# A change to a kernel

A Trainium2 kernel in Tile for eight cores. Each change is traced through the code before it is run; then its result is given, and at the end why.

## The inputs

From the reference program:

~~~python
kernel_name = 'mk_vit_tower_d1_tok_img1024_r4_658b71'
~~~

The reference program's inputs, by name, type and shape, before any split over the cores:

~~~text
x: bfloat16 [32, 3, 64, 64]
L0_tok_W: bfloat16 [256, 768]
L0_tok_b: bfloat16 [256]
L0_attn_w_q: bfloat16 [256, 1024]
L0_attn_w_k: bfloat16 [256, 1024]
L0_attn_w_v: bfloat16 [256, 1024]
L0_attn_w_u: bfloat16 [1024, 256]
L0_attn_b_u: bfloat16 [256]
L0_ffn_router_weight: bfloat16 [32, 256]
L0_ffn_e_score_bias: bfloat16 [32]
L0_ffn_gate_up_proj: bfloat16 [32, 256, 256]
L0_ffn_down_proj: bfloat16 [32, 256, 128]
L0_ffn_shared_gate_w: bfloat16 [256, 256]
L0_ffn_shared_up_w: bfloat16 [256, 256]
L0_ffn_shared_down_w: bfloat16 [256, 256]
~~~

## The kernel

This version passes the check below.

~~~python
import concourse.bass as bass
from concourse import mybir
BF = mybir.dt.bfloat16
FH = mybir.dt.float16
F32 = mybir.dt.float32
I32 = mybir.dt.int32
ALU = mybir.AluOpType
ACT = mybir.ActivationFunctionType
AX = mybir.AxisListType
ENG = mybir.EngineType
GROUPS = [list(range(8))]
LN64 = 4.1588830833596715
def input_shard_spec():
    c = ("core_a", "core_b", "hbm")
    return {
        "x": (c, None, None, None),
        "L0_ffn_gate_up_proj": (c, None, None),
        "L0_ffn_down_proj": (c, None, None),
    }
def kernel(tc, ins, outs):
    nc = tc.nc
    out = outs[0]
    vcopy, scopy = nc.vector.tensor_copy, nc.scalar.copy
    with (
        tc.sbuf_pool(name="sb", bufs=1) as sb,
        tc.psum_pool(name="ps", bufs=6) as psp,
        tc.psum_pool(name="fp", bufs=1) as fpp,
        tc.psum_pool(name="wp", bufs=1) as wpp,
        tc.manual_schedule(engines={ENG.PE, ENG.Activation, ENG.DVE, ENG.SP, ENG.Pool}),
    ):
        def tile(shape, dt, name):
            return sb.tile(shape, dt, name=name)
        def ps(shape, dt=F32):
            return psp.tile(shape, dt, name="mm", tag="mm")
        def tp(shape, dt=BF):
            return psp.tile(shape, dt, name="tps", tag="mm")
        x_sb = tile([48, 4, 256], BF, "x_sb")
        nc.sync.dma_start(out=x_sb[:], in_=ins["x"][:, :, :, :].rearrange("b c (n r) w -> (c n) b (r w)", r=4))
        w_sb = tile([128, 2, 768], BF, "w_sb")
        wsrc = ins["L0_tok_W"][:, :].rearrange("(j p) f -> p j f", p=128)
        nc.scalar.dma_start(out=w_sb[:, 0], in_=wsrc[:, 0])
        nc.sync.dma_start(out=w_sb[:, 1], in_=wsrc[:, 1])
        b_sb = tile([1, 256], BF, "b_sb")
        nc.scalar.dma_start(out=b_sb[:], in_=ins["L0_tok_b"][:].unsqueeze(0))
        bu_sb = tile([1, 256], BF, "bu_sb")
        nc.scalar.dma_start(out=bu_sb[:], in_=ins["L0_attn_b_u"][:].unsqueeze(0))
        wqkv = {n: tile([128, 2, 1024], BF, "w" + n) for n in ("q", "k", "v")}
        wu = tile([128, 8, 256], BF, "wu")
        def load_w(n):
            nc.sync.dma_start(out=wqkv[n][:], in_=ins["L0_attn_w_" + n][:, :].rearrange("(j p) f -> p j f", p=128))
        load_w("q")
        load_w("k")
        nc.sync.dma_start(out=wu[:], in_=ins["L0_attn_w_u"][:, :].rearrange("(j p) f -> p j f", p=128))
        load_w("v")
        gu = tile([128, 8, 256], BF, "gu")
        nc.sync.dma_start(out=gu[:], in_=ins["L0_ffn_gate_up_proj"][:, :, :].rearrange("e (j p) h -> p (e j) h", p=128))
        r_sb = tile([32, 256], BF, "r_sb")
        nc.sync.dma_start(out=r_sb[:], in_=ins["L0_ffn_router_weight"][:, :])
        sh = {}
        for n in ("gate", "up", "down"):
            t = tile([128, 2, 256], BF, "sh_" + n)
            nc.sync.dma_start(out=t[:], in_=ins[f"L0_ffn_shared_{n}_w"][:, :].rearrange("(j p) f -> p j f", p=128))
            sh[n] = t
        dn = tile([128, 8, 128], BF, "dn")
        nc.sync.dma_start(out=dn[:], in_=ins["L0_ffn_down_proj"][:, :, :].rearrange("e (j p) i -> p (e j) i", p=128))
        eb_sb = tile([64, 32], BF, "eb_sb")
        nc.sync.dma_start(out=eb_sb[:], in_=ins["L0_ffn_e_score_bias"][:].partition_broadcast(64))
        nc.scalar.preload_act_table_set("natural_log_exp_and_others")
        zt = tile([128, 256], BF, "zt")
        nc.vector.memset(zt[:], 0.0)
        wps = wpp.tile([128, 256], F32, name="wps")
        def warm(n):
            for _ in range(n):
                nc.tensor.matmul(wps[:, 0:128], lhsT=zt[:, 0:128], rhs=zt[:, 0:128], start=True, stop=True)
        warm(18)
        ident = tile([128, 128], BF, "ident")
        nc.gpsimd.memset(ident[:], 1.0)
        nc.gpsimd.affine_select(out=ident[:], in_=ident[:], compare_op=ALU.is_equal, fill=0.0, base=0,
                                pattern=[[-1, 128]], channel_multiplier=1)
        qi = tile([128, 16], I32, "qi")
        ki = tile([128, 16], I32, "ki")
        nc.gpsimd.iota(qi[:], pattern=[[0, 16]], base=0, channel_multiplier=1)
        nc.gpsimd.iota(ki[:], pattern=[[1, 16]], base=0, channel_multiplier=0)
        own = tile([128, 4, 64], BF, "own")
        nc.gpsimd.memset(own[:], 1.0)
        nc.gpsimd.affine_select(out=own[:], in_=own[:], compare_op=ALU.is_ge, fill=0.0, base=0,
                                pattern=[[128, 4], [-8, 64]], channel_multiplier=1)
        nc.gpsimd.affine_select(out=own[:], in_=own[:], compare_op=ALU.is_ge, fill=0.0, base=7,
                                pattern=[[-128, 4], [8, 64]], channel_multiplier=-1)
        pblk = tile([128, 8, 64], FH, "pblk")
        nc.gpsimd.memset(pblk[:], 0.0)
        onesh = tile([128, 128], FH, "onesh")
        nc.vector.memset(onesh[:], 1.0 / 256.0)
        onesb = tile([128, 128], BF, "onesb")
        nc.vector.memset(onesb[:], 1.0 / 256.0)
        eps = tile([128, 1], F32, "eps")
        nc.vector.memset(eps[:], 1e-5)
        ln64 = tile([128, 1], F32, "ln64")
        nc.vector.memset(ln64[:], -LN64)
        ones1 = tile([1, 64], BF, "ones1")
        nc.vector.memset(ones1[:], 1.0)
        qblk = tile([128, 8, 4, 2, 16], FH, "qblk")
        nc.vector.memset(qblk[:], 0.0)
        identh = tile([128, 128], FH, "identh")
        vcopy(identh[:], ident[:])
        nc.vector.tensor_single_scalar(qi[:], qi[:], 15, op=ALU.bitwise_and)
        mask = tile([128, 16], BF, "mask")
        nc.vector.tensor_tensor(out=mask[:], in0=ki[:], in1=qi[:], op=ALU.is_gt)
        nc.vector.tensor_scalar_mul(mask[:], mask[:], -1.0e30)
        pid = nc.vector.partition_id()
        selc = tile([32, 4], BF, "selc")
        vcopy(selc[:], ident[0:32, bass.ds(pid * 4, 4)])
        sel = tile([32, 4, 128], BF, "sel")
        vcopy(sel[:], selc[:].unsqueeze(2).to_broadcast([32, 4, 128]))
        xps = [tp([128, 4, 4, 48]) for _ in range(2)]
        for u in range(2):
            for r in range(4):
                for b in range(4):
                    nc.tensor.transpose(xps[u][u * 64:u * 64 + 64, b, r, :], x_sb[:, b, r * 64:r * 64 + 64], ident[0:48, 0:48])
        xT = tile([128, 6, 64], BF, "xT")
        for u in range(2):
            sl = slice(u * 64, u * 64 + 64)
            src = xps[u][sl].rearrange("p b (r o) (c n) -> p o r c b n", o=2, c=3)
            dst = xT[sl].rearrange("p (r k) (b n) -> p r k b n", r=2, b=4)
            for h in range(2):
                vcopy(dst[:, h, 2 - 2 * u], src[:, 1 - u, h, 1])
                vcopy(dst[:, h, u:u + 2], src[:, u, h, 0:3:2])
        wT = tile([128, 6, 256], BF, "wT")
        for j in range(2):
            for g in range(2):
                t = tp([128, 3, 128])
                for i in range(3):
                    c = g * 3 + i
                    nc.tensor.transpose(t[:, i, :], w_sb[:, j, c * 128:(c + 1) * 128], ident[:])
                (vcopy if (j, g) == (1, 0) else scopy)(wT[:, g * 3:g * 3 + 3, j * 128:(j + 1) * 128], t[:])
        fin = fpp.tile([64, 256], F32, name="fin")
        nc.tensor.matmul(fin[:], lhsT=ones1[:], rhs=b_sb[:], start=True, stop=False)
        def fin_patch(c0, c1):
            for c in range(c0, c1):
                nc.tensor.matmul(fin[:], lhsT=xT[:, c, :], rhs=wT[:, c, :], start=False, stop=False)
        hT = ps([128, 2, 64])
        for j in range(2):
            nc.tensor.matmul(hT[:, j, :], lhsT=b_sb[:, j * 128:(j + 1) * 128], rhs=ones1[:], start=True, stop=False)
            for c in range(6):
                nc.tensor.matmul(hT[:, j, :], lhsT=wT[:, c, j * 128:(j + 1) * 128], rhs=xT[:, c, :], start=False, stop=c == 5)
        fin_patch(0, 2)
        hT16 = tile([128, 2, 64], FH, "hT16")
        vcopy(hT16[:], hT[:])
        mn = ps([128, 64])
        for k in range(2):
            nc.tensor.matmul(mn[:], lhsT=onesh[:], rhs=hT16[:, k, :], start=k == 0, stop=k == 1)
        xc = tile([128, 2, 64], FH, "xc")
        nc.vector.tensor_tensor(out=xc[:], in0=hT16[:], in1=mn[:].unsqueeze(1).to_broadcast([128, 2, 64]), op=ALU.subtract)
        buc = tile([1, 256], FH, "buc")
        bum = tile([1, 1], F32, "bum")
        nc.vector.tensor_reduce(out=bum[:], in_=bu_sb[:], axis=AX.X, op=ALU.add)
        nc.vector.tensor_scalar_mul(bum[:], bum[:], 1.0 / 256.0)
        nc.vector.tensor_scalar(out=buc[:], in0=bu_sb[:], scalar1=bum[:], scalar2=None, op0=ALU.subtract)
        hT32 = tile([128, 2, 64], F32, "hT32")
        scopy(hT32[:], hT[:])
        sq = tile([128, 2, 64], BF, "sq")
        nc.vector.tensor_tensor(out=sq[:], in0=xc[:], in1=xc[:], op=ALU.mult)
        sqd = tile([128, 2, 4, 2, 16], BF, "sqd")
        xcb = xc[:].rearrange("p k (b q) -> p (k b) q", b=4).unsqueeze(2).to_broadcast([128, 8, 2, 16])
        nc.gpsimd.tensor_tensor(out=sqd[:].rearrange("p k b r q -> p (k b) r q"), in0=xcb, in1=xcb, op=ALU.mult)
        fin_patch(2, 4)
        kT = tile([128, 8, 64], FH, "kT")
        qk = {}
        def proj(n, g):
            dst = ps([128, 4, 64])
            for p in range(4):
                a = g * 4 + p
                for k in range(2):
                    nc.tensor.matmul(dst[:, p, :], lhsT=wqkv[n][:, k, a * 128:(a + 1) * 128], rhs=xc[:, k, :], start=k == 0, stop=k == 1)
            qk[n, g] = dst
        def qevac(g, par, eng):
            sl = slice(par * 64, par * 64 + 64)
            eng(qblk[sl, g * 4:(g + 1) * 4, :, par, :], qk["q", g][sl].rearrange("p a (b q) -> p a b q", b=4))
        proj("q", 0)
        var = ps([128, 64])
        for k in range(2):
            nc.tensor.matmul(var[:], lhsT=onesb[:], rhs=sq[:, k, :], start=k == 0, stop=k == 1)
        proj("q", 1)
        qevac(0, 0, vcopy)
        qevac(0, 1, vcopy)
        rs1 = tile([128, 64], F32, "rs1")
        nc.scalar.activation(out=rs1[:], in_=var[:], func=ACT.Ln, bias=eps[:])
        nc.scalar.activation(out=rs1[:], in_=rs1[:], func=ACT.Exp, scale=-0.5)
        qevac(1, 0, scopy)
        qevac(1, 1, scopy)
        proj("k", 0)
        proj("k", 1)
        for g in range(2):
            nc.vector.tensor_tensor(out=kT[:, g * 4:(g + 1) * 4], in0=qk["k", g][:],
                                    in1=rs1[:].unsqueeze(1).to_broadcast([128, 4, 64]), op=ALU.mult)
        n1 = tile([128, 2, 64], FH, "n1")
        nc.vector.tensor_tensor(out=n1[:], in0=xc[:], in1=rs1[:].unsqueeze(1).to_broadcast([128, 2, 64]), op=ALU.mult)
        sp = ps([128, 8, 16])
        nc.tensor.matmul(sp[:], lhsT=ident[:], rhs=mask[:].unsqueeze(1).to_broadcast([128, 8, 16]), start=True, stop=False)
        vd = ps([128, 1])
        for k in range(2):
            nc.tensor.matmul(vd[:], lhsT=sqd[:, k].rearrange("p b r q -> p (b r q)"), rhs=onesb[:, 0:1], start=k == 0, stop=k == 1)
        fin_patch(4, 6)
        rq = tile([128, 1], F32, "rq")
        nc.scalar.activation(out=rq[:], in_=vd[:], func=ACT.Ln, bias=eps[:])
        nc.scalar.activation(out=rq[:], in_=rq[:], func=ACT.Exp, scale=-0.5, bias=ln64[:])
        warm(2)
        for p in range(8):
            for b in range(4):
                nc.tensor.matmul(sp[32 * b:32 * b + 32, p, :], lhsT=qblk[:, p, b].rearrange("p r q -> p (r q)"),
                                 rhs=kT[:, p, b * 16:(b + 1) * 16], start=False, stop=p == 7)
            if p == 3:
                warm(2)
        wmh = tile([128, 8], FH, "wmh")
        half, w = wu[:, 4:8], 256
        while w > 1:
            w //= 2
            nxt = tile([128, 4, w], F32, f"wsum{w}")
            nc.gpsimd.tensor_tensor(out=nxt[:], in0=half[:, :, 0:w], in1=half[:, :, w:2 * w], op=ALU.add)
            half = nxt
        nc.gpsimd.tensor_scalar_mul(wmh[:, 4:8], half[:].rearrange("p a w -> p (a w)"), 1.0 / 256.0)
        wma = tile([128, 4], F32, "wma")
        wjunk = tile([128, 256], BF, "wjunk")
        def rowsum(p):
            nc.scalar.activation(out=wjunk[:], in_=wu[:, p, :], func=ACT.Copy, accum_out=wma[:, p:p + 1])
        v_sb = tile([64, 1024], FH, "v_sb")
        vps = []
        for hlf in range(2):
            vp = ps([64, 512])
            for k in range(2):
                nc.tensor.matmul(vp[:], lhsT=n1[:, k, :], rhs=wqkv["v"][:, k, hlf * 512:(hlf + 1) * 512], start=k == 0, stop=k == 1)
            vps.append(vp)
        rowsum(0)
        rowsum(1)
        guT = tile([128, 2, 8, 128], BF, "guT")
        dnT = tile([128, 8, 128], BF, "dnT")
        shT = {n: tile([128, 2, 256], BF, "shT_" + n) for n in ("gate", "up", "down")}
        rT = tile([128, 2, 32], BF, "rT")
        def t_router(eng):
            t = tp([128, 2, 32])
            for k in range(2):
                nc.tensor.transpose(t[:, k, :], r_sb[:, k * 128:(k + 1) * 128], ident[0:32, 0:32])
            eng(rT[:], t[:])
        def t_gu(k, hf, eng):
            t = tp([128, 4, 128])
            for i in range(4):
                nc.tensor.transpose(t[:, i, :], gu[:, hf * 4 + i, k * 128:(k + 1) * 128], ident[:])
            eng(guT[:, k, hf * 4:(hf + 1) * 4], t[:])
        def t_dn(hf, eng):
            t = tp([128, 4, 128])
            for i in range(4):
                nc.tensor.transpose(t[:, i, :], dn[:, hf * 4 + i, :], ident[:])
            eng(dnT[:, hf * 4:(hf + 1) * 4], t[:])
        def t_sh(n, eng):
            t = tp([128, 2, 256])
            for k in range(2):
                for j in range(2):
                    nc.tensor.transpose(t[:, k, j * 128:(j + 1) * 128], sh[n][:, j, k * 128:(k + 1) * 128], ident[:])
            eng(shT[n][:], t[:])
        mx = tile([128, 8], F32, "mx")
        nc.vector.tensor_reduce(out=mx[:], in_=sp[:], axis=AX.X, op=ALU.max)
        sc = tile([128, 8, 16], F32, "sc")
        nc.vector.tensor_tensor(out=sc[:], in0=sp[:], in1=mx[:].unsqueeze(2).to_broadcast([128, 8, 16]), op=ALU.subtract)
        xc32 = tile([128, 2, 64], F32, "xc32")
        nc.vector.tensor_tensor(out=xc32[:], in0=hT32[:], in1=mn[:].unsqueeze(1).to_broadcast([128, 2, 64]), op=ALU.subtract)
        ex = tile([128, 8, 16], F32, "ex")
        nc.scalar.activation(out=ex[:], in_=sc[:], func=ACT.Exp, scale=rq[:])
        for hlf in range(2):
            scopy(v_sb[:, hlf * 512:(hlf + 1) * 512], vps[hlf][:])
        warm(14)
        sm = tile([128, 8], F32, "sm")
        nc.vector.tensor_reduce(out=sm[:], in_=ex[:], axis=AX.X, op=ALU.add)
        nc.vector.reciprocal(sm[:], sm[:])
        for b in (3, 0, 1, 2):
            s = slice(32 * b, 32 * b + 32)
            eng = nc.gpsimd if b == 3 else nc.vector
            eng.tensor_tensor(out=pblk[s, :, b * 16:(b + 1) * 16], in0=ex[s],
                              in1=sm[s].unsqueeze(2).to_broadcast([32, 8, 16]), op=ALU.mult)
        pT = tile([64, 8, 128], FH, "pT")
        for g, eng in ((0, vcopy), (1, scopy)):
            t = tp([64, 4, 128], FH)
            for p in range(4):
                nc.tensor.transpose(t[:, p, :], pblk[:, g * 4 + p, :], identh[:])
            eng(pT[:, g * 4:(g + 1) * 4], t[:])
        rowsum(2)
        rowsum(3)
        t_gu(0, 0, vcopy)
        warm(2)
        aT = tile([128, 8, 64], FH, "aT")
        for g, eng in ((0, vcopy), (1, scopy)):
            pv = ps([128, 4, 4, 2, 16])
            for p in range(4):
                a = g * 4 + p
                nc.tensor.matmul(pv[:, p].rearrange("p b r q -> p (b r q)"), lhsT=v_sb[:, a * 128:(a + 1) * 128], rhs=pT[:, a, :], start=True, stop=True)
            for par in range(2):
                s = slice(par * 64, par * 64 + 64)
                eng(aT[s, g * 4:(g + 1) * 4, :].rearrange("p a (b q) -> p a b q", b=4), pv[s, :, :, par, :])
        nc.vector.tensor_scalar_mul(wmh[:, 0:4], wma[:], 1.0 / 256.0)
        t_gu(1, 0, scopy)
        t_router(vcopy)
        t_gu(0, 1, scopy)
        mo = ps([128, 64])
        for p in range(8):
            nc.tensor.matmul(mo[:], lhsT=wmh[:, p:p + 1].to_broadcast([128, 128]), rhs=aT[:, p, :], start=p == 0, stop=p == 7)
        xm = tile([128, 2, 64], F32, "xm")
        nc.vector.tensor_tensor(out=xm[:], in0=xc32[:], in1=mo[:].unsqueeze(1).to_broadcast([128, 2, 64]), op=ALU.subtract)
        oT = ps([128, 2, 64])
        for j in range(2):
            nc.tensor.matmul(oT[:, j, :], lhsT=buc[:, j * 128:(j + 1) * 128], rhs=ones1[:], start=True, stop=False)
            for p in range(8):
                nc.tensor.matmul(oT[:, j, :], lhsT=wu[:, p, j * 128:(j + 1) * 128], rhs=aT[:, p, :], start=False, stop=p == 7)
        h1c = tile([128, 2, 64], F32, "h1c")
        nc.vector.tensor_tensor(out=h1c[:], in0=oT[:], in1=xm[:], op=ALU.add)
        sq2 = tile([128, 2, 64], BF, "sq2")
        nc.vector.tensor_tensor(out=sq2[:], in0=h1c[:], in1=h1c[:], op=ALU.mult)
        nc.tensor.matmul(fin[:], lhsT=ones1[:], rhs=bu_sb[:], start=False, stop=False)
        def fin_attn(p0, p1):
            for p in range(p0, p1):
                nc.tensor.matmul(fin[:], lhsT=aT[:, p, :], rhs=wu[:, p, :], start=False, stop=False)
        fin_attn(0, 3)
        var2 = ps([128, 64])
        for k in range(2):
            nc.tensor.matmul(var2[:], lhsT=onesb[:], rhs=sq2[:, k, :], start=k == 0, stop=k == 1)
        t_sh("gate", vcopy)
        t_gu(1, 1, vcopy)
        fin_attn(3, 6)
        rs2 = tile([128, 64], F32, "rs2")
        nc.scalar.activation(out=rs2[:], in_=var2[:], func=ACT.Ln, bias=eps[:])
        nc.scalar.activation(out=rs2[:], in_=rs2[:], func=ACT.Exp, scale=-0.5)
        n2 = tile([128, 2, 64], FH, "n2")
        nc.vector.tensor_tensor(out=n2[:], in0=h1c[:], in1=rs2[:].unsqueeze(1).to_broadcast([128, 2, 64]), op=ALU.mult)
        every = tile([128, 8, 128], FH, "every")
        comb_all = tile([32, 8, 64], BF, "comb_all")
        with tc.collective(replica_groups=GROUPS, shared_outs=[every[:]], sems=1) as cc:
            (r0,) = cc.sems
            i0 = cc.remote_dma_broadcast_einops(every[:], n2[:].rearrange("p k t -> p (k t)"), remote_sem=r0, repeat="R p f -> S p R f")
            cc.wait_inc(r0, i0, acquire=[every[:]])
        lp = ps([64, 32])
        for k in range(2):
            nc.tensor.matmul(lp[:], lhsT=n2[:, k, :], rhs=rT[:, k, :], start=k == 0, stop=k == 1)
        nmx = tile([64, 1], F32, "nmx")
        nc.vector.tensor_reduce(out=nmx[:], in_=lp[:], axis=AX.X, op=ALU.max, negate=True)
        re = tile([64, 32], F32, "re")
        rsum = tile([64, 1], F32, "rsum")
        nc.scalar.activation(out=re[:], in_=lp[:], func=ACT.Exp, bias=nmx[:], accum_out=rsum[:])
        nc.scalar.preload_act_table_set("silu_and_others")
        fin_attn(6, 8)
        t_sh("up", vcopy)
        warm(6)
        rrec = tile([64, 1], F32, "rrec")
        nc.vector.reciprocal(rrec[:], rsum[:])
        corr = tile([64, 32], F32, "corr")
        nc.vector.scalar_tensor_tensor(out=corr[:], in0=re[:], scalar=rrec[:], in1=eb_sb[:], op0=ALU.mult, op1=ALU.add)
        top = tile([64, 8], F32, "top")
        nc.vector.max(out=top[:], in_=corr[:])
        nc.vector.memset(top[:, 6:8], 3.0e38)
        repl = tile([64, 32], F32, "repl")
        nc.vector.match_replace(out=repl[:], in_to_replace=top[:], in_values=corr[:], imm_value=-3.0e38)
        num = tile([64, 32], F32, "num")
        ssum = tile([64, 1], F32, "ssum")
        nc.vector.scalar_tensor_tensor(out=num[:], in0=repl[:], scalar=-3.0e38, in1=re[:], op0=ALU.is_le, op1=ALU.mult, accum_out=ssum[:])
        den = tile([64, 1], F32, "den")
        nc.vector.tensor_scalar(out=den[:], in0=ssum[:], scalar1=rrec[:], scalar2=1e-12, op0=ALU.mult, op1=ALU.max)
        nc.vector.reciprocal(den[:], den[:])
        comb = tile([64, 32], BF, "comb")
        nc.vector.tensor_scalar(out=comb[:], in0=num[:], scalar1=rrec[:], scalar2=den[:], op0=ALU.mult, op1=ALU.mult)
        ev = every[:].rearrange("p r (k t) -> p k t r", k=2)
        cv = comb_all[:].rearrange("e r t -> e t r")
        def gate_up(e):
            res = []
            for j in range(2):
                dst = ps([128, 512])
                for k in range(2):
                    nc.tensor.matmul(dst[:].rearrange("p (t r) -> p t r", r=8), lhsT=guT[:, k, 2 * e + j, :], rhs=ev[:, k], start=k == 0, stop=k == 1)
                res.append(dst)
            return res
        def act_mul(e, gup):
            sg = tile([128, 512], BF, f"sg{e}")
            nc.scalar.activation(out=sg[:], in_=gup[0][:], func=ACT.Silu)
            t1 = tile([128, 512], BF, f"t1{e}")
            nc.vector.tensor_tensor(out=t1[:], in0=sg[:], in1=gup[1][:], op=ALU.mult)
            return t1
        def weight(e):
            wb = ps([128, 512])
            nc.tensor.matmul(wb[:].rearrange("p (t r) -> p t r", r=8), lhsT=sel[:, e, :], rhs=cv, start=True, stop=True)
            ws = tile([128, 512], BF, f"ws{e}")
            scopy(ws[:], wb[:])
            return ws
        def weigh(e, t1, ws):
            hm = tile([128, 512], BF, f"hm{e}")
            nc.vector.tensor_tensor(out=hm[:], in0=t1[:], in1=ws[:], op=ALU.mult)
            return hm
        def down(e, hm):
            for c in range(4):
                nc.tensor.matmul(d[c // 2][:, c % 2, :], lhsT=hm[:, c * 128:(c + 1) * 128],
                                 rhs=dnT[:, 2 * e:2 * e + 2, :].rearrange("p j h -> p (j h)"), start=e == 0 and c % 2 == 0, stop=e == 3 and c % 2 == 1)
        gup0 = gate_up(0)
        ct = tp([32, 64])
        nc.tensor.transpose(ct[:], comb[:], ident[0:64, 0:64])
        cT = tile([32, 64], BF, "cT")
        vcopy(cT[:], ct[:])
        with tc.collective(replica_groups=GROUPS, shared_outs=[comb_all[:]], sems=1) as cc:
            (r1,) = cc.sems
            i1 = cc.remote_dma_broadcast_einops(comb_all[:], cT[:], remote_sem=r1, repeat="R p f -> S p R f")
            cc.wait_inc(r1, i1, acquire=[comb_all[:]])
        t10 = act_mul(0, gup0)
        gup1 = gate_up(1)
        t11 = act_mul(1, gup1)
        sgu = ps([128, 4, 64])
        for h, w in ((0, shT["gate"]), (1, shT["up"])):
            for j in range(2):
                for k in range(2):
                    nc.tensor.matmul(sgu[:, 2 * h + j, :], lhsT=w[:, k, j * 128:(j + 1) * 128], rhs=n2[:, k, :], start=k == 0, stop=k == 1)
        t_dn(0, scopy)
        ssg = tile([128, 2, 64], F32, "ssg")
        nc.scalar.activation(out=ssg[:], in_=sgu[:, 0:2], func=ACT.Silu)
        shm = tile([128, 2, 64], BF, "shm")
        nc.vector.tensor_tensor(out=shm[:], in0=ssg[:], in1=sgu[:, 2:4], op=ALU.mult)
        gup2 = gate_up(2)
        t_dn(1, scopy)
        w0 = weight(0)
        hm0 = weigh(0, t10, w0)
        t12 = act_mul(2, gup2)
        w1 = weight(1)
        hm1 = weigh(1, t11, w1)
        gup3 = gate_up(3)
        t13 = act_mul(3, gup3)
        w2 = weight(2)
        hm2 = weigh(2, t12, w2)
        d = [ps([128, 2, 256]) for _ in range(2)]
        down(0, hm0)
        down(1, hm1)
        w3 = weight(3)
        hm3 = weigh(3, t13, w3)
        t_sh("down", scopy)
        for j in range(2):
            nc.tensor.matmul(fin[:], lhsT=shm[:, j, :], rhs=shT["down"][:, j, :], start=False, stop=False)
        down(2, hm2)
        down(3, hm3)
        part = tile([128, 4, 256], BF, "part")
        scopy(part[:, 0:2, :], d[0][:])
        vcopy(part[:, 2:4, :], d[1][:])
        recv = tile([128, 4, 256], BF, "recv")
        with tc.collective(replica_groups=GROUPS, shared_outs=[recv[:]], sems=1) as cc:
            (r2,) = cc.sems
            i2 = cc.remote_dma_broadcast_einops(recv[:], part[:], remote_sem=r2, rearrange="R (t S) c h -> S (t R) c h")
            cc.wait_inc(r2, i2, acquire=[recv[:]])
        warm(8)
        for c in range(4):
            nc.tensor.matmul(fin[:], lhsT=own[:, c, :], rhs=recv[:, c, :], start=False, stop=c == 3)
        mine = tile([64, 256], BF, "mine")
        vcopy(mine[:], fin[:])
        fin_all = tile([64, 8, 256], BF, "fin_all")
        with tc.collective(replica_groups=GROUPS, shared_outs=[fin_all[:]], sems=1) as cc:
            (r3,) = cc.sems
            i3 = cc.remote_dma_broadcast_einops(fin_all[:], mine[:], remote_sem=r3, repeat="R p f -> S p R f")
            cc.wait_inc(r3, i3, acquire=[fin_all[:]])
        nc.sync.dma_start(out=out[:, :, :].rearrange("(r b) n h -> (b n) r h", r=8), in_=fin_all[:])
~~~

## The check

Each version is built for the chip and then run in the instruction-level simulator with its race detector on. The run must end, and the outputs must be finite and agree with the reference within bounds. A version can fail by a data race, a semaphore race, a deadlock, NaN or inf, wrong values, a read of memory that it has not written, or a refusal by the build. The simulator fills memory that was never written with NaN and refuses most reads of bytes that still belong to an earlier tile. Tile gives a tile its slot at its first write; tiles of one tag take their slots in the order in which the code first writes them, while other ready work may be reordered; a deadlock over slots is found when the kernel is built.

## Change 1, to the kernel above

~~~diff
--- before.py
+++ after.py
@@ -107,24 +107,21 @@
         mask = tile([128, 16], BF, "mask")
         nc.vector.tensor_tensor(out=mask[:], in0=ki[:], in1=qi[:], op=ALU.is_gt)
         nc.vector.tensor_scalar_mul(mask[:], mask[:], -1.0e30)
-        pid = nc.vector.partition_id()
-        selc = tile([32, 4], BF, "selc")
-        vcopy(selc[:], ident[0:32, bass.ds(pid * 4, 4)])
-        sel = tile([32, 4, 128], BF, "sel")
-        vcopy(sel[:], selc[:].unsqueeze(2).to_broadcast([32, 4, 128]))
-        xps = [tp([128, 4, 4, 48]) for _ in range(2)]
-        for u in range(2):
-            for r in range(4):
-                for b in range(4):
-                    nc.tensor.transpose(xps[u][u * 64:u * 64 + 64, b, r, :], x_sb[:, b, r * 64:r * 64 + 64], ident[0:48, 0:48])
+        xp = tp([128, 4, 2, 48])
+        for r in range(2):
+            for b in range(4):
+                nc.tensor.transpose(xp[:, b, r, :], x_sb[:, b, r * 128:r * 128 + 128], ident[0:48, 0:48])
+        warm(5)
         xT = tile([128, 6, 64], BF, "xT")
-        for u in range(2):
-            sl = slice(u * 64, u * 64 + 64)
-            src = xps[u][sl].rearrange("p b (r o) (c n) -> p o r c b n", o=2, c=3)
-            dst = xT[sl].rearrange("p (r k) (b n) -> p r k b n", r=2, b=4)
-            for h in range(2):
-                vcopy(dst[:, h, 2 - 2 * u], src[:, 1 - u, h, 1])
-                vcopy(dst[:, h, u:u + 2], src[:, u, h, 0:3:2])
+        for o in range(2):
+            src = xp[o * 64:o * 64 + 64].rearrange("p b r (c n) -> p r c b n", c=3)
+            for u in (o, 1 - o):
+                dst = xT[u * 64:u * 64 + 64].rearrange("p (r k) (b n) -> p r k b n", r=2, b=4)
+                for h in range(2):
+                    if u == o:
+                        vcopy(dst[:, h, o:o + 2], src[:, h, 0:3:2])
+                    else:
+                        vcopy(dst[:, h, 2 * u], src[:, h, 1])
         wT = tile([128, 6, 256], BF, "wT")
         for j in range(2):
             for g in range(2):
@@ -133,8 +130,12 @@
                     c = g * 3 + i
                     nc.tensor.transpose(t[:, i, :], w_sb[:, j, c * 128:(c + 1) * 128], ident[:])
                 (vcopy if (j, g) == (1, 0) else scopy)(wT[:, g * 3:g * 3 + 3, j * 128:(j + 1) * 128], t[:])
+        pid = nc.vector.partition_id()
+        selc = tile([32, 4], BF, "selc")
+        vcopy(selc[:], ident[0:32, bass.ds(pid * 4, 4)])
+        sel = tile([32, 4, 128], BF, "sel")
+        vcopy(sel[:], selc[:].unsqueeze(2).to_broadcast([32, 4, 128]))
         fin = fpp.tile([64, 256], F32, name="fin")
-        nc.tensor.matmul(fin[:], lhsT=ones1[:], rhs=b_sb[:], start=True, stop=False)
         def fin_patch(c0, c1):
             for c in range(c0, c1):
                 nc.tensor.matmul(fin[:], lhsT=xT[:, c, :], rhs=wT[:, c, :], start=False, stop=False)
@@ -143,19 +144,16 @@
             nc.tensor.matmul(hT[:, j, :], lhsT=b_sb[:, j * 128:(j + 1) * 128], rhs=ones1[:], start=True, stop=False)
             for c in range(6):
                 nc.tensor.matmul(hT[:, j, :], lhsT=wT[:, c, j * 128:(j + 1) * 128], rhs=xT[:, c, :], start=False, stop=c == 5)
-        fin_patch(0, 2)
+        warm(2)
         hT16 = tile([128, 2, 64], FH, "hT16")
         vcopy(hT16[:], hT[:])
         mn = ps([128, 64])
         for k in range(2):
             nc.tensor.matmul(mn[:], lhsT=onesh[:], rhs=hT16[:, k, :], start=k == 0, stop=k == 1)
+        nc.tensor.matmul(fin[:], lhsT=ones1[:], rhs=b_sb[:], start=True, stop=False)
+        fin_patch(0, 2)
         xc = tile([128, 2, 64], FH, "xc")
         nc.vector.tensor_tensor(out=xc[:], in0=hT16[:], in1=mn[:].unsqueeze(1).to_broadcast([128, 2, 64]), op=ALU.subtract)
-        buc = tile([1, 256], FH, "buc")
-        bum = tile([1, 1], F32, "bum")
-        nc.vector.tensor_reduce(out=bum[:], in_=bu_sb[:], axis=AX.X, op=ALU.add)
-        nc.vector.tensor_scalar_mul(bum[:], bum[:], 1.0 / 256.0)
-        nc.vector.tensor_scalar(out=buc[:], in0=bu_sb[:], scalar1=bum[:], scalar2=None, op0=ALU.subtract)
         hT32 = tile([128, 2, 64], F32, "hT32")
         scopy(hT32[:], hT[:])
         sq = tile([128, 2, 64], BF, "sq")
@@ -163,7 +161,6 @@
         sqd = tile([128, 2, 4, 2, 16], BF, "sqd")
         xcb = xc[:].rearrange("p k (b q) -> p (k b) q", b=4).unsqueeze(2).to_broadcast([128, 8, 2, 16])
         nc.gpsimd.tensor_tensor(out=sqd[:].rearrange("p k b r q -> p (k b) r q"), in0=xcb, in1=xcb, op=ALU.mult)
-        fin_patch(2, 4)
         kT = tile([128, 8, 64], FH, "kT")
         qk = {}
         def proj(n, g):
@@ -181,6 +178,7 @@
         for k in range(2):
             nc.tensor.matmul(var[:], lhsT=onesb[:], rhs=sq[:, k, :], start=k == 0, stop=k == 1)
         proj("q", 1)
+        fin_patch(2, 4)
         qevac(0, 0, vcopy)
         qevac(0, 1, vcopy)
         rs1 = tile([128, 64], F32, "rs1")
@@ -201,6 +199,7 @@
         for k in range(2):
             nc.tensor.matmul(vd[:], lhsT=sqd[:, k].rearrange("p b r q -> p (b r q)"), rhs=onesb[:, 0:1], start=k == 0, stop=k == 1)
         fin_patch(4, 6)
+        warm(5)
         rq = tile([128, 1], F32, "rq")
         nc.scalar.activation(out=rq[:], in_=vd[:], func=ACT.Ln, bias=eps[:])
         nc.scalar.activation(out=rq[:], in_=rq[:], func=ACT.Exp, scale=-0.5, bias=ln64[:])
@@ -213,13 +212,12 @@
                 warm(2)
         wmh = tile([128, 8], FH, "wmh")
         half, w = wu[:, 4:8], 256
-        while w > 1:
+        while w > 32:
             w //= 2
             nxt = tile([128, 4, w], F32, f"wsum{w}")
             nc.gpsimd.tensor_tensor(out=nxt[:], in0=half[:, :, 0:w], in1=half[:, :, w:2 * w], op=ALU.add)
             half = nxt
-        nc.gpsimd.tensor_scalar_mul(wmh[:, 4:8], half[:].rearrange("p a w -> p (a w)"), 1.0 / 256.0)
-        wma = tile([128, 4], F32, "wma")
+        wma = tile([128, 8], F32, "wma")
         wjunk = tile([128, 256], BF, "wjunk")
         def rowsum(p):
             nc.scalar.activation(out=wjunk[:], in_=wu[:, p, :], func=ACT.Copy, accum_out=wma[:, p:p + 1])
@@ -232,6 +230,10 @@
             vps.append(vp)
         rowsum(0)
         rowsum(1)
+        bum = tile([1, 1], F32, "bum")
+        buc = tile([1, 256], FH, "buc")
+        nc.scalar.activation(out=buc[:], in_=bu_sb[:], func=ACT.Copy, scale=-1.0 / 256.0, accum_out=bum[:])
+        nc.scalar.activation(out=buc[:], in_=bu_sb[:], func=ACT.Identity, bias=bum[:])
         guT = tile([128, 2, 8, 128], BF, "guT")
         dnT = tile([128, 8, 128], BF, "dnT")
         shT = {n: tile([128, 2, 256], BF, "shT_" + n) for n in ("gate", "up", "down")}
@@ -267,15 +269,14 @@
         nc.scalar.activation(out=ex[:], in_=sc[:], func=ACT.Exp, scale=rq[:])
         for hlf in range(2):
             scopy(v_sb[:, hlf * 512:(hlf + 1) * 512], vps[hlf][:])
-        warm(14)
+        warm(10)
         sm = tile([128, 8], F32, "sm")
         nc.vector.tensor_reduce(out=sm[:], in_=ex[:], axis=AX.X, op=ALU.add)
-        nc.vector.reciprocal(sm[:], sm[:])
         for b in (3, 0, 1, 2):
             s = slice(32 * b, 32 * b + 32)
-            eng = nc.gpsimd if b == 3 else nc.vector
+            eng = nc.vector
             eng.tensor_tensor(out=pblk[s, :, b * 16:(b + 1) * 16], in0=ex[s],
-                              in1=sm[s].unsqueeze(2).to_broadcast([32, 8, 16]), op=ALU.mult)
+                              in1=sm[s].unsqueeze(2).to_broadcast([32, 8, 16]), op=ALU.divide)
         pT = tile([64, 8, 128], FH, "pT")
         for g, eng in ((0, vcopy), (1, scopy)):
             t = tp([64, 4, 128], FH)
@@ -285,6 +286,8 @@
         rowsum(2)
         rowsum(3)
         t_gu(0, 0, vcopy)
+        nc.vector.tensor_reduce(out=wma[:, 4:8], in_=half[:], axis=AX.X, op=ALU.add)
+        nc.vector.tensor_scalar_mul(wmh[:], wma[:], 1.0 / 256.0)
         warm(2)
         aT = tile([128, 8, 64], FH, "aT")
         for g, eng in ((0, vcopy), (1, scopy)):
@@ -295,7 +298,6 @@
             for par in range(2):
                 s = slice(par * 64, par * 64 + 64)
                 eng(aT[s, g * 4:(g + 1) * 4, :].rearrange("p a (b q) -> p a b q", b=4), pv[s, :, :, par, :])
-        nc.vector.tensor_scalar_mul(wmh[:, 0:4], wma[:], 1.0 / 256.0)
         t_gu(1, 0, scopy)
         t_router(vcopy)
         t_gu(0, 1, scopy)
@@ -309,6 +311,7 @@
             nc.tensor.matmul(oT[:, j, :], lhsT=buc[:, j * 128:(j + 1) * 128], rhs=ones1[:], start=True, stop=False)
             for p in range(8):
                 nc.tensor.matmul(oT[:, j, :], lhsT=wu[:, p, j * 128:(j + 1) * 128], rhs=aT[:, p, :], start=False, stop=p == 7)
+        t_gu(1, 1, scopy)
         h1c = tile([128, 2, 64], F32, "h1c")
         nc.vector.tensor_tensor(out=h1c[:], in0=oT[:], in1=xm[:], op=ALU.add)
         sq2 = tile([128, 2, 64], BF, "sq2")
@@ -317,18 +320,20 @@
         def fin_attn(p0, p1):
             for p in range(p0, p1):
                 nc.tensor.matmul(fin[:], lhsT=aT[:, p, :], rhs=wu[:, p, :], start=False, stop=False)
-        fin_attn(0, 3)
+        fin_attn(0, 2)
         var2 = ps([128, 64])
         for k in range(2):
             nc.tensor.matmul(var2[:], lhsT=onesb[:], rhs=sq2[:, k, :], start=k == 0, stop=k == 1)
         t_sh("gate", vcopy)
-        t_gu(1, 1, vcopy)
-        fin_attn(3, 6)
+        t_dn(0, scopy)
+        fin_attn(2, 5)
         rs2 = tile([128, 64], F32, "rs2")
         nc.scalar.activation(out=rs2[:], in_=var2[:], func=ACT.Ln, bias=eps[:])
         nc.scalar.activation(out=rs2[:], in_=rs2[:], func=ACT.Exp, scale=-0.5)
         n2 = tile([128, 2, 64], FH, "n2")
         nc.vector.tensor_tensor(out=n2[:], in0=h1c[:], in1=rs2[:].unsqueeze(1).to_broadcast([128, 2, 64]), op=ALU.mult)
+        t_dn(1, scopy)
+        t_sh("up", scopy)
         every = tile([128, 8, 128], FH, "every")
         comb_all = tile([32, 8, 64], BF, "comb_all")
         with tc.collective(replica_groups=GROUPS, shared_outs=[every[:]], sems=1) as cc:
@@ -344,13 +349,10 @@
         rsum = tile([64, 1], F32, "rsum")
         nc.scalar.activation(out=re[:], in_=lp[:], func=ACT.Exp, bias=nmx[:], accum_out=rsum[:])
         nc.scalar.preload_act_table_set("silu_and_others")
-        fin_attn(6, 8)
-        t_sh("up", vcopy)
-        warm(6)
-        rrec = tile([64, 1], F32, "rrec")
-        nc.vector.reciprocal(rrec[:], rsum[:])
+        fin_attn(5, 8)
+        warm(12)
         corr = tile([64, 32], F32, "corr")
-        nc.vector.scalar_tensor_tensor(out=corr[:], in0=re[:], scalar=rrec[:], in1=eb_sb[:], op0=ALU.mult, op1=ALU.add)
+        nc.vector.scalar_tensor_tensor(out=corr[:], in0=eb_sb[:], scalar=rsum[:], in1=re[:], op0=ALU.mult, op1=ALU.add)
         top = tile([64, 8], F32, "top")
         nc.vector.max(out=top[:], in_=corr[:])
         nc.vector.memset(top[:, 6:8], 3.0e38)
@@ -360,10 +362,9 @@
         ssum = tile([64, 1], F32, "ssum")
         nc.vector.scalar_tensor_tensor(out=num[:], in0=repl[:], scalar=-3.0e38, in1=re[:], op0=ALU.is_le, op1=ALU.mult, accum_out=ssum[:])
         den = tile([64, 1], F32, "den")
-        nc.vector.tensor_scalar(out=den[:], in0=ssum[:], scalar1=rrec[:], scalar2=1e-12, op0=ALU.mult, op1=ALU.max)
-        nc.vector.reciprocal(den[:], den[:])
+        nc.vector.tensor_scalar(out=den[:], in0=rsum[:], scalar1=1e-12, scalar2=ssum[:], op0=ALU.mult, op1=ALU.max)
         comb = tile([64, 32], BF, "comb")
-        nc.vector.tensor_scalar(out=comb[:], in0=num[:], scalar1=rrec[:], scalar2=den[:], op0=ALU.mult, op1=ALU.mult)
+        nc.vector.tensor_scalar(out=comb[:], in0=num[:], scalar1=den[:], scalar2=None, op0=ALU.divide)
         ev = every[:].rearrange("p r (k t) -> p k t r", k=2)
         cv = comb_all[:].rearrange("e r t -> e t r")
         def gate_up(e):
@@ -395,6 +396,7 @@
                 nc.tensor.matmul(d[c // 2][:, c % 2, :], lhsT=hm[:, c * 128:(c + 1) * 128],
                                  rhs=dnT[:, 2 * e:2 * e + 2, :].rearrange("p j h -> p (j h)"), start=e == 0 and c % 2 == 0, stop=e == 3 and c % 2 == 1)
         gup0 = gate_up(0)
+        gup1 = gate_up(1)
         ct = tp([32, 64])
         nc.tensor.transpose(ct[:], comb[:], ident[0:64, 0:64])
         cT = tile([32, 64], BF, "cT")
@@ -404,23 +406,20 @@
             i1 = cc.remote_dma_broadcast_einops(comb_all[:], cT[:], remote_sem=r1, repeat="R p f -> S p R f")
             cc.wait_inc(r1, i1, acquire=[comb_all[:]])
         t10 = act_mul(0, gup0)
-        gup1 = gate_up(1)
         t11 = act_mul(1, gup1)
         sgu = ps([128, 4, 64])
         for h, w in ((0, shT["gate"]), (1, shT["up"])):
             for j in range(2):
                 for k in range(2):
                     nc.tensor.matmul(sgu[:, 2 * h + j, :], lhsT=w[:, k, j * 128:(j + 1) * 128], rhs=n2[:, k, :], start=k == 0, stop=k == 1)
-        t_dn(0, scopy)
+        gup2 = gate_up(2)
         ssg = tile([128, 2, 64], F32, "ssg")
         nc.scalar.activation(out=ssg[:], in_=sgu[:, 0:2], func=ACT.Silu)
         shm = tile([128, 2, 64], BF, "shm")
         nc.vector.tensor_tensor(out=shm[:], in0=ssg[:], in1=sgu[:, 2:4], op=ALU.mult)
-        gup2 = gate_up(2)
-        t_dn(1, scopy)
         w0 = weight(0)
+        t12 = act_mul(2, gup2)
         hm0 = weigh(0, t10, w0)
-        t12 = act_mul(2, gup2)
         w1 = weight(1)
         hm1 = weigh(1, t11, w1)
         gup3 = gate_up(3)
@@ -429,27 +428,28 @@
         hm2 = weigh(2, t12, w2)
         d = [ps([128, 2, 256]) for _ in range(2)]
         down(0, hm0)
-        down(1, hm1)
         w3 = weight(3)
         hm3 = weigh(3, t13, w3)
+        down(1, hm1)
         t_sh("down", scopy)
+        down(2, hm2)
         for j in range(2):
             nc.tensor.matmul(fin[:], lhsT=shm[:, j, :], rhs=shT["down"][:, j, :], start=False, stop=False)
-        down(2, hm2)
         down(3, hm3)
         part = tile([128, 4, 256], BF, "part")
-        scopy(part[:, 0:2, :], d[0][:])
-        vcopy(part[:, 2:4, :], d[1][:])
+        vcopy(part[:, 0:2, :], d[0][:])
+        scopy(part[:, 2:4, :], d[1][:])
         recv = tile([128, 4, 256], BF, "recv")
         with tc.collective(replica_groups=GROUPS, shared_outs=[recv[:]], sems=1) as cc:
             (r2,) = cc.sems
             i2 = cc.remote_dma_broadcast_einops(recv[:], part[:], remote_sem=r2, rearrange="R (t S) c h -> S (t R) c h")
             cc.wait_inc(r2, i2, acquire=[recv[:]])
-        warm(8)
+        warm(10)
         for c in range(4):
             nc.tensor.matmul(fin[:], lhsT=own[:, c, :], rhs=recv[:, c, :], start=False, stop=c == 3)
         mine = tile([64, 256], BF, "mine")
-        vcopy(mine[:], fin[:])
+        vcopy(mine[:, 0:128], fin[:, 0:128])
+        vcopy(mine[:, 128:256], fin[:, 128:256])
         fin_all = tile([64, 8, 256], BF, "fin_all")
         with tc.collective(replica_groups=GROUPS, shared_outs=[fin_all[:]], sems=1) as cc:
             (r3,) = cc.sems
~~~

### Trace

1. The diff, in order.
   - Patch stage: two tiles `xps` become one `xp = tp([128, 4, 2, 48])`, tag `mm`. Eight transposes replace 32, `warm(5)` is added, and the copies into `xT` [128, 6, 64] are reindexed.
   - `pid`, `selc` and `sel` move below `wT`. The opening matmul of `fin` moves after `mn`, and the `fin_patch` calls move with `warm` calls between them.
   - `buc`/`bum` move from VectorE to two ScalarE activations.
   - The `wmh` halving stops at w=32. `wma` grows to 8 columns and a `tensor_reduce` fills columns 4:8.
   - Softmax: the reciprocal is dropped, `ALU.divide` is used, and all four `pblk` blocks go to VectorE.
   - `t_gu(1,1)`, `t_dn` and `t_sh("up")` move earlier; `fin_attn` is split 2/3/3.
   - Router: `corr`, `den` and `comb` are rewritten without `rrec`.
   - Expert stage: `gup1`, `gup2`, `down(1)`, `down(2)` and the `fin` shared matmuls are reordered; the engines of `part` swap; `mine` is copied in halves.

2. Patch stage, sizes and source mapping. `xp` uses 4·2·48·2 = 768 bytes per partition, inside one 2 KiB bank.
   - Old transpose for row r put column `r*64+p` of `x_sb` at partition u·64+p, and the view `(r o)` split r = 2r'+o. Thus old `src[:, o, r', c]` is column (2r'+o)·64+p.
   - New transpose r' covers columns r'·128 to r'·128+127, so partition o·64+p holds column r'·128+o·64+p, which is the same column. Reading `xp[o*64:o*64+64]` at [r', c] therefore yields the old value. The source side closes.

3. Patch stage, destination, old code. `dst` splits the 6 columns as (r k) with r=2, k=3.
   - u=0 (partitions 0–63): `dst[:, h, 2 - 2 * u]` writes k=2 and `dst[:, h, u:u+2]` writes k=0,1.
   - u=1 (partitions 64–127): k=0 from the first, and k=1,2 from the second.
   - Each half receives all three k for both h, so all six columns of all 128 partitions are covered.

4. Patch stage, destination, new code. Question: do the four (o, u) trips cover the same set?
   - o=0, u=0: `dst[:, h, o:o + 2]` writes k=0,1 on partitions 0–63.
   - o=0, u=1: `dst[:, h, 2 * u]` writes k=2 on partitions 64–127. The old code put this source (o=0, c=1) at k=0.
   - o=1, u=1: `o:o+2` writes k=1,2 on partitions 64–127, overwriting the k=2 just written.
   - o=1, u=0: `2 * u` writes k=0 on partitions 0–63, overwriting the first trip's k=0. The old code put this source at k=2.
   
   Covered: partitions 0–63 have k=0,1; partitions 64–127 have k=1,2. Nothing writes k=2 on 0–63 or k=0 on 64–127. With h=0,1 the holes are columns c=2 and c=5 on partitions 0–63, and c=0 and c=3 on partitions 64–127.

5. Is there another writer of `xT`, or can those bytes go unread? `xT` is created by `tile(...)` from pool `sb` with its own name; no memset of it is printed, and only these copies write it. Its readers use every partition: `rhs=xT[:, c, :]` for c in 0..5 in `hT`, and `lhsT=xT[:, c, :]` in `fin_patch`. At c=0 the first matmul contracts over 128 partitions, of which 64–127 were never written. `wT[:, 0, ...]` is written on all partitions, and a NaN times any weight stays NaN. The read of unwritten bytes is certain on every schedule and on every core.

6. `fin` order. Its opening matmul with `start=True` now follows `mn` and precedes `fin_patch(0, 2)`, still the first writer of the `fin` bank. `warm` writes only `wps`, in its own pool. The Trainium skill's PSUM page says a starting matmul clears the bits of its own bank and quadrants, so the groups stay separate. Closed by `fpp` and `wpp` being different pools.

7. `buc`. The first activation writes scaled junk to `buc` and the sum of −b/256 to `bum`; the second overwrites `buc` with b+`bum`, which is b minus the mean. The first reader is the `oT` matmul, later. The bias is [1,1] against a one-partition input. Closed.

8. `wmh`. Widths 128, 64, 32 are produced, leaving `half` [128, 4, 32]. The reduce along X gives [128, 4] into `wma[:, 4:8]`; `rowsum(0..3)` fill 0:4 before `tensor_scalar_mul(wmh[:], wma[:], ...)`. All eight columns are written before `mo` reads them. The scale of 1/256 is applied once.

9. Softmax and router algebra. ex/sm equals the former product. `corr` becomes eb·rsum+re, the old value times the positive rsum, so the ranking is unchanged. `den` = max(rsum·1e-12, ssum), and num/den equals the former ratio. `num` still tests `repl` against −3.0e38. `pblk` entries outside the blocks keep their memset zeros.

10. Slots of tag `mm` in the expert stage. The order of first writes is gup0 (2), gup1 (2), `ct`, `sgu`: six tiles after `lp`, which is read by the router ops before them. gup2 then needs two slots, and `act_mul(0)` frees two: its Silu and multiply wait only on gup0 and are already in the queues. `w0` and `w1` need two more, and `act_mul(1)` frees two. gup3 needs two, and `ct` and `sgu` free two, the latter's freed by `shm`. `w2` and the two tiles of `d` need three, and gup2 and `w0` free three; `w3` and the `t_sh` tile need two, and `w1` and gup3 free three. Every freeing instruction sits before its waiter in code order, so no cycle arises.

11. Tail. `down(1)`, `down(2)` and `down(3)` still run after `down(0)`, whose c%2==0 start opens each `d` bank; the stop comes at e=3. The two `mine` copies cover columns 0:256. `dnT`, `guT[1,1]` and `shT["up"]` are filled earlier than before, from loads tracked by tile; their readers come later.

12. Weighing. Steps 6 to 11 leave no fault. Step 4's `2 * u` leaves a quarter-pattern of `xT` unwritten (and displaces the sources meant for it), and step 5 shows the `hT` matmul at c=0 reads it. Misplaced values are secondary: the unwritten bytes are met first. They are NaN-filled, so the same fault could be reported as NaN, but its cause is a read of memory never written. The forecast is a failure at the first matmuls over `xT`.

Verdict before the run: it reads memory that it has not written, or goes out of bounds (chance of passing: 2 in 100).

### Result

The version read memory that it had not written, or went out of bounds.

~~~text
concourse.bass_interp.WorkerFailure: Worker process crashed during simulation: 1 (exit code 1), 2 (exit code 1), 3 (exit code 1), 4 (exit code 1), 5 (exit code 1), 6 (exit code 1), 7 (exit code 1), 8 (exit code 1)
Worker 1 raised RuntimeError: Attempt to read data for sbuf tensor xT_206 (id: 35) accessed memory that's partially uninitialized
(The other workers' errors are in this exception's `raised`, and on stderr.)
~~~

## Trying a fix

Steps 4 and 5 found this fault: the partly uninitialized `xT_206` is the `xT` whose holes they list. The index `2 * u` sets it off. A repair must supply k=0 for u=1 and k=2 for u=0, which is `2 - 2 * u`.

~~~diff
--- before.py
+++ after.py
@@ -122,5 +122,5 @@
                         vcopy(dst[:, h, o:o + 2], src[:, h, 0:3:2])
                     else:
-                        vcopy(dst[:, h, 2 * u], src[:, h, 1])
+                        vcopy(dst[:, h, 2 - 2 * u], src[:, h, 1])
         wT = tile([128, 6, 256], BF, "wT")
         for j in range(2):
~~~

With the patch, partitions 0–63 receive k=0,1 from o=0 and k=2 from o=1, and partitions 64–127 receive k=1,2 from o=1 and k=0 from o=0. That fills all six columns once, with the old sources. No tile or slot is added. The remaining risk lies in what the crash hid: the `ALU.divide` forms, the ScalarE mean of `bu_sb` and the reordered expert stage, none of which shows a fault on reading. Chance of passing: 90 in 100.

The patched version stopped with an error in the simulator.

~~~text
concourse.bass_interp.WorkerFailure: Worker process crashed during simulation: 1 (exit code 1), 2 (exit code 1), 3 (exit code 1), 4 (exit code 1), 5 (exit code 1), 6 (exit code 1), 7 (exit code 1), 8 (exit code 1)
Worker 1 raised NotImplementedError: DVE TensorTensor wait:S[DVE_88]>=34 out=[dt.float16@pblk_172_set+49200:[[512, 32], [64, 8], [1, 16]]] in=[dt.float32@ex_414_set+12288:[[128, 32], [1, 128]], dt.float32@sm_428_set+768:[[8, 32], [1, 8], [0, 16]]] op=AluOpType.divide  layer=timed_kernel: divide has no VectorE implementation on trn2 (neuron-cc rejects it); use GpSimd
(The other workers' errors are in this exception's `raised`, and on stderr.)
~~~

### A second try, on top of the first

The first fault is gone: `xT` is no longer named, and the run now stops later, in the softmax, at a fault the first one hid. The message names a DVE TensorTensor with output `pblk_172`, inputs `ex_414` and `sm_428` and `op=AluOpType.divide`, and says that divide has no VectorE implementation on trn2. That is the `eng.tensor_tensor` of the `pblk` loop, where the change set `eng = nc.vector`, dropped the reciprocal of `sm` and wrote `op=ALU.divide`. A repair must form the quotient with operations that VectorE has: one `nc.vector.reciprocal` of `sm`, then `ALU.mult`. Moving the divides to GpSimd would undo the change's move of all blocks to VectorE. `comb` holds the same slip, `op0=ALU.divide` in a VectorE `tensor_scalar`, and gets the same cure through `den`.

~~~diff
--- before.py
+++ after.py
@@ -273,9 +273,10 @@
         sm = tile([128, 8], F32, "sm")
         nc.vector.tensor_reduce(out=sm[:], in_=ex[:], axis=AX.X, op=ALU.add)
+        nc.vector.reciprocal(sm[:], sm[:])
         for b in (3, 0, 1, 2):
             s = slice(32 * b, 32 * b + 32)
             eng = nc.vector
             eng.tensor_tensor(out=pblk[s, :, b * 16:(b + 1) * 16], in0=ex[s],
-                              in1=sm[s].unsqueeze(2).to_broadcast([32, 8, 16]), op=ALU.divide)
+                              in1=sm[s].unsqueeze(2).to_broadcast([32, 8, 16]), op=ALU.mult)
         pT = tile([64, 8, 128], FH, "pT")
         for g, eng in ((0, vcopy), (1, scopy)):
@@ -365,5 +366,6 @@
         nc.vector.tensor_scalar(out=den[:], in0=rsum[:], scalar1=1e-12, scalar2=ssum[:], op0=ALU.mult, op1=ALU.max)
         comb = tile([64, 32], BF, "comb")
-        nc.vector.tensor_scalar(out=comb[:], in0=num[:], scalar1=den[:], scalar2=None, op0=ALU.divide)
+        nc.vector.reciprocal(den[:], den[:])
+        nc.vector.tensor_scalar(out=comb[:], in0=num[:], scalar1=den[:], scalar2=None, op0=ALU.mult)
         ev = every[:].rearrange("p r (k t) -> p k t r", k=2)
         cv = comb_all[:].rearrange("e r t -> e t r")
~~~

No `ALU.divide` remains. Both reciprocals are in-place forms that the passing kernel used, on `sm` and `den`. Each softmax row sum is at least the exponential of its maximum, and `den` is at least rsum·1e-12, so neither is zero. No tile is added. What is left is the code after the softmax that has not yet run, among it the `den` form with an immediate before a pointer scalar, and the reordered expert stage. Both read as sound. Chance of passing: 90 in 100.

The patched version passed the check.

The pass confirms the completed `xT`, the multiply forms and the reordered stages on this check; the patched version was not run on a chip. The patch cures both faults and gives up part of the change: the two divides, for which two reciprocals come back. The hunks for `sm` and `comb` ran only together, so neither is proven alone. No run reached the divide of `comb`; that it is the same slip is inferred from the message's general wording about VectorE. The first forecast's "none of which shows a fault on reading" is false of `ALU.divide`.

## Why change 1 failed

The simulator refuses a plain matmul's read of unwritten bytes; the wrong index is plain from the code. Before the change, `2 - 2 * u` sent the cross-half source to the one k that each half still lacked.

The wrong index alone would do harm on a chip too (not run; by the second message, neuron-cc rejects the change's divide before that): the matmuls would use leftover SBUF bytes, and the writes of the o=0 and o=1 trips would collide on k=2 and k=0, losing patch data.

The second fault falls under another rule, which the second message gives: an operation must exist on the engine it is issued to. The kernel before the change kept to it by taking reciprocals of `sm` and `den` and multiplying. Equal algebra does not make the quotient available on VectorE.

The trace in hindsight. The forecast was right for the first stop, by the right cause. Steps 3 to 5 decided it: the four (o, u) trips recount as stated, and `xT` has no other writer.

The trace missed the second fault. Step 9 checked `ALU.divide` only as algebra, without asking whether VectorE has it, so step 12's "Steps 6 to 11 leave no fault" is false.

Two further wordings are false, neither on the point that decided. Step 1 says that the `fin_patch` calls move "with `warm` calls between them": only the first two move, and no `warm` call stands between any of the three; the new ones come before `fin_patch(0, 2)` and after `fin_patch(4, 6)`. Step 12 calls the hole a "quarter-pattern": each half of the partitions misses two of six columns, which is a third of `xT`.

The pass of the patched version bears out the order that steps 6, 10 and 11 argued and that no cycle over slots arises, and the algebra of step 9 once the quotients are formed by reciprocal and multiply.

To carry over. When a loop that fills a tile by partition halves and column groups is reindexed, list every (half, column) pair each trip writes and compare it with what the readers touch; a swapped loop variable can leave holes and overwrites. When an operation is replaced by an equal one, check also that the engine has it.
